# A change to a kernel

A Trainium2 kernel in raw Bass. Each change is traced through the code before it is run; then its result is given, and at the end why.

## The inputs

From the reference program:

~~~python
kernel_name = 'mk_sandwich_d2_jaxref_r8_893c63'
~~~

The reference program's inputs, by name, type and shape:

~~~text
L0_attn_x: float32 [4, 512, 256]
L0_attn_A_log: float32 [256, 16]
L0_attn_D: float32 [256]
L0_attn_W_xproj: float32 [96, 256]
L0_attn_W_dt: float32 [256, 64]
L0_attn_b_dt: float32 [256]
L0_ffn_gamma: float32 [256]
L0_ffn_beta: float32 [256]
L0_ffn_weight: float32 [256, 256]
L0_ffn_bias: float32 [256]
L0_ffn_alpha: float32 [256]
L1_attn_W_delta: float32 [256, 128]
L1_attn_W_dt: float32 [128, 256]
L1_attn_b_dt: float32 [256]
L1_attn_W_B: float32 [256, 16]
L1_attn_W_C: float32 [256, 16]
L1_attn_A_log: float32 [256, 16]
L1_attn_D: float32 [256]
L1_ffn_gate_w: float32 [16, 256]
L1_ffn_w1: float32 [16, 176, 256]
L1_ffn_w2: float32 [16, 256, 176]
L1_ffn_w3: float32 [16, 176, 256]
L1_ffn_sw1: float32 [352, 256]
L1_ffn_sw2: float32 [256, 352]
L1_ffn_sw3: float32 [352, 256]
~~~

## The kernel

This version passes the check below. Parts that the changes do not touch are left out, as marked.

~~~python
import concourse.bass as bass
from concourse import mybir
from contextlib import ExitStack
F32 = mybir.dt.float32
BF16 = mybir.dt.bfloat16
U32 = mybir.dt.uint32
ALU = mybir.AluOpType
ACT = mybir.ActivationFunctionType
AX = mybir.AxisListType
P = 128
D = 256
H = D // P
BATCH, SEQ = 4, 512
T = BATCH * SEQ
C = T // P
CQ = 4
# ... lines 17 to 22 stand in the diff
IR = INTER - P
SR = 2 * INTER - 2 * P
EPS = 1e-5
STEPS = BATCH * N
STATE_RING, ABAR_RING, CREP_RING, V_RING, B_RING = 4, 4, 4, 4, 2
PAIR = 2 * N
UNIT = P // 2
UNIT_BITS = 6
UNITS = 2 * T // UNIT + E - 1
# ... lines 32 to 35 left out
PERIOD = 8
SUM_LAG = 3
INVERSE_AT = 7
# ... lines 39 to 45 stand in the diff
        def sb(name, shape, dt=F32):
            return ctx.enter_context(nc.sbuf_tensor(name, shape, dt))
        def sem(name):
            return ctx.enter_context(nc.semaphore(name))
        X = sb("residual", [P, C, D])
        tok_a = sb("tok_a", [P, C, D])
        feat_a = sb("feat_a", [P, H, T])
        arena = sb("arena", [P, 3 * H * T // 1])
        dtT = arena[:, 0:H * T].rearrange("p (h t) -> p h t", h=H)
        uT = arena[:, H * T:2 * H * T].rearrange("p (h t) -> p h t", h=H)
        state = arena[:, 2 * H * T:2 * H * T + STATE_RING * H * SEQ].rearrange("p (r t) -> p r t", r=STATE_RING)
# ... lines 57 to 59 left out
        d_diag = uT[:, 0, 0:H * P].rearrange("p (h d) -> p h d", h=H)
        ring_end = (CREP_RING + 2 * H) * SEQ
        rings = sb("rings", [P, ring_end + 2 * T])
        crep = rings[:, 0:CREP_RING * SEQ].rearrange("p (r t) -> p r t", r=CREP_RING)
        bcT = rings[0:2 * N, ring_end:ring_end + T]
        v_ring = rings[:, ring_end:ring_end + V_RING * CQ * D].rearrange("p (r c d) -> p r c d", r=V_RING, c=CQ)
        dtpT = rings[:, ring_end + T:ring_end + 2 * T]
        bc_rows = [dtpT[RANK[0]:RANK[0] + 2 * N, :], bcT]
# ... lines 68 to 73 left out
        ident = sb("ident", [P, P])
        b_tok = sb("b_tok", [P, C, N])
        ident_bf = sb("ident_bf", [P, P], BF16)
# ... lines 77 to 84 stand in the diff
        fw_signT = sb("fw_signT", [P, H, D], BF16)
        gatew_sb = sb("gatew_sb", [P, H, E])
        upper_sb = sb("upper_sb", [P, P])
        ones = sb("ones", [P, P])
# ... lines 89 to 115 left out
        inv_p = [(inv_p0[0], slice(0, C // 2)), (inv_p0[1], slice(C // 2, C)), (inv_p1, slice(0, C))]
# ... lines 117 to 156 left out
        silu = late[:, 0:2 * INTER].rearrange("p (k i) -> p k i", k=2)
        gated = late[:, 2 * INTER:6 * INTER].rearrange("p (k i) -> p k i", k=2)
        gatedT = late[:, 6 * INTER:].rearrange("p (k a t) -> p k a t", k=2, a=4)
# ... lines 160 to 175 stand in the diff
        ld_ident, ld_ffn, ld_gate, ld_w13, ld_w2, stored = (
            sem(n) for n in ("ld_ident", "ld_ffn", "ld_gate", "ld_w13", "ld_w2", "stored"))
        ld_x = [sem(f"ld_x{q}") for q in range(Q)]
        ld_win, ld_dt, ld_ssm = ([sem(f"{n}{l}") for l in range(2)] for n in ("ld_win", "ld_dt", "ld_ssm"))
# ... lines 180 to 184 left out
        tr_ready, tr_copied = sem("tr_ready"), sem("tr_copied")
        d_ready = sem("d_ready")
        ftr_ready, ftr_copied = sem("ftr_ready"), sem("ftr_copied")
# ... lines 188 to 200 stand in the diff
        bc_copied, btok_ready, btok_copied = sem("bc_copied"), sem("btok_ready"), sem("btok_copied")
        utr_ready, utr_copied = sem("utr_ready"), sem("utr_copied")
        c_stored = [sem(f"c_stored{q}") for q in range(Q)]
# ... lines 204 to 210 left out
        fsign_in, fsign_out, fwT_ready, fwT_copied = (
            sem(n) for n in ("fsign_in", "fsign_out", "fwT_ready", "fwT_copied"))
# ... lines 213 to 226 left out
        y_loaded = [[sem(f"y_loaded{k}{q}") for q in range(Q)] for k in range(2)]
        rows_added = sem("rows_added")
        weights_ready, mix_ready, mixed = sem("weights_ready"), sem("mix_ready"), sem("mixed")
# ... lines 230 to 237 stand in the diff
            ("b_cols", 0), ("log", 2), ("pre", 3), ("u_turn", 0), ("log", 3), ("decays", 0), ("u_turn", 1), ("decays", 1),
            ("u_turn", 2), ("u_turn", 3)]
        tensor_first = [
            ("turn", 0), ("proj", 0), ("turn", 1), ("pre", 0), ("proj", 1), ("turn", 2), ("pre", 1), ("proj", 2), ("turn", 3),
            ("pre", 2), ("proj", 3), ("pre", 3), ("dt", 0), ("b_cols", 1), ("u_turn", 0), ("u_turn", 1), ("u_turn", 2)]
        vector_middle = [
# ... lines 244 to 265 stand in the diff
                       ("x_stat", 1), ("turn", 2), ("x_stat", 2), ("turn", 3), ("x_stat", 3), ("x_norm", 0)]
        tensor_last = [("turn", 0), ("turn", 1), ("gate", 0), ("turn", 2), ("gate", 1), ("turn", 3), ("gate", 2), ("gate", 3)]
        pool_last = [("y_add", 0), ("y_add", 1), ("y_add", 2), ("y_add", 3)]
# ... lines 269 to 272 left out
        mix_part = [slice(0, CQ), slice(CQ, 2 * CQ), slice(2 * CQ, 3 * CQ), slice(3 * CQ, 3 * CQ + 2), slice(3 * CQ + 2, C)]
# ... lines 274 to 276 left out
            return mixed_in[c // CQ][c % CQ // 2][:, c % 2 * D:(c % 2 + 1) * D]
        def last_y(c):
            return ysum_of[c // CQ % 2][c % CQ // 2][:, c % 2 * D:(c % 2 + 1) * D]
# ... lines 280 to 285 stand in the diff
            return ((mom_y, std_y, rstd_y) if name[0] == "y" and l == 1 else (mom_r, std_r, rstd_r) if name[0] == "r" else
                    (mom, std, rstd))
        block = ctx.enter_context(nc.Block())
        @block.sync
        def _(sp):
            def load_x(q):
                g = slice(q * CQ, (q + 1) * CQ)
                sp.dma_start(X[:, g, :], x.rearrange("(c p) d -> p c d", p=P)[:, g, :]).then_inc(ld_x[q], 16)
# ... lines 294 to 300 stand in the diff
            load_ssm(0)
            for q in range(2, Q):
                load_x(q)
            sp.dma_start(fw_sb[:, :, :], weight.rearrange("(h p) d -> p h d", p=P)).then_inc(ld_ffn, 16)
            for dst, src in ((gamma_sb, gamma), (beta_sb, beta), (bias_sb, bias), (alpha_sb, alpha)):
                sp.dma_start(dst[:, :], src).then_inc(ld_ffn, 16)
            for l in range(2):
                sp.dma_start(a_sb[l][:, :, :], a_log[l].rearrange("(h p) n -> p h n", p=P)).then_inc(ld_ssm[l], 16)
                sp.dma_start(dskip_sb[l][:, :], d_skip[l]).then_inc(ld_ssm[l], 16)
            load_ssm(1)
            sp.dma_start(gatew_sb[:, :, :], gate_wt.rearrange("(h p) e -> p h e", p=P)).then_inc(ld_gate, 16)
            sp.dma_start(upper_sb[:, :], upper).then_inc(ld_gate, 16)
            sp.dma_start(counts_sb[:, :], counts.partition_broadcast(P)).then_inc(ld_gate, 16)
            sp.dma_start(row_sb[:, :], row_id).then_inc(ld_gate, 16)
            def store_c(l):
                for q in range(Q):
                    t = slice(q * SEQ, (q + 1) * SEQ)
                    sp.wait_ge(bc_copied if l else proj_copied, q + 1)
                    sp.dma_start(c_rows[l][:, t], bc_rows[l][N:2 * N, t]).then_inc(c_stored[q], 16)
            def load_c(l, s):
                b, n = batch_state(s)
                if n == 0:
                    sp.wait_ge(c_stored[b], 16 * (l + 1))
                if s >= CREP_RING or l:
                    sp.wait_ge(hc_ready, l * STEPS + s + 1 - CREP_RING)
                sp.dma_start(crep[:, s % CREP_RING, :], c_rows[l][n, b * SEQ:(b + 1) * SEQ].partition_broadcast(P))\
# ... lines 327 to 331 left out
            for s in range(STEPS):
                load_c(1, s)
                if s == 0:
                    sp.wait_ge(dt_ready, 2 * BATCH * H)
                if s % 2 == 0:
                    for e in range(s // 2 * ES // (STEPS // 2), (s // 2 + 1) * ES // (STEPS // 2)):
                        sp.dma_start(w13_sb[:, :, e, :], w13[e].rearrange("(h p) i -> p h i", p=P)).then_inc(ld_w13, 16)
            sp.wait_ge(state_free, 2 * STEPS)
            sp.dma_start(w2a[:, E:ES, :], w2s[0:2 * P, :].rearrange("(k p) d -> p k d", p=P)).then_inc(ld_w2, 16)
            sp.dma_start(w2_last, w2s[2 * P:2 * INTER, :]).then_inc(ld_w2, 16)
            sp.dma_start(w2a[:, 0:E, :], w2[:, 0:P, :].rearrange("e p d -> p e d")).then_inc(ld_w2, 16)
            sp.dma_start(w2b[:, 0:E, :], w2[:, P:2 * P, :].rearrange("e p d -> p e d")).then_inc(ld_w2, 16)
            for q in range(Q):
                g = slice(q * CQ, (q + 1) * CQ)
                sp.wait_ge(rows_normed, (q + 1) * CQ)
                sp.dma_start(x_rows.rearrange("(p c) d -> p c d", p=P)[:, g, :], tok_a[:, g, :]).then_inc(rows_stored, 16)
            for k in range(Y_RING):
                sp.wait_ge(y_stored[k], 16 * len(range(k, TILES, Y_RING)))
            for q in range(Q):
                for k in range(2):
                    first = TILES * P + k * T
                    sp.dma_start(y_k[k][:, q * CQ:(q + 1) * CQ, :],
                                 y_tok[first:first + T, :].rearrange("(p c) d -> p c d", p=P)[:, q * CQ:(q + 1) * CQ, :]).then_inc(y_loaded[k][q], 16)
            for c in (*range(0, CQ, 2), *range(2 * CQ, 3 * CQ, 2), *range(CQ, 2 * CQ, 2), *range(3 * CQ, C, 2)):
                if c < 2 * CQ:
                    sp.wait_ge(sum_ready, c // 2 + 1)
                else:
                    sp.wait_ge(out_ready, c // 2 + 1 - CQ)
                sp.dma_start(out.rearrange("(c p) d -> p c d", p=P)[:, c:c + 2, :], X[:, c:c + 2, :]).then_inc(stored, 16)
            sp.wait_ge(stored, 16 * C // 2)
        @block.vector
        def _(dve):
# ... lines 364 to 366 left out
            def done(ins, times=1):
                steps[0] += times
                return ins.then_inc(dve_done, 1)
            def settle():
                dve.wait_ge(dve_done, steps[0])
# ... lines 372 to 385 left out
            def scale(name, q):
# ... lines 387 to 391 left out
            def y_shift(g):
                done(dve.scalar_tensor_tensor(shift[:, g], mom[:, g, 0], -1.0, rstd[:, g], ALU.mult, ALU.mult))
                settle()
                dve.scalar_tensor_tensor(shift[:, g], shift[:, g], 1.0, kept[:, g], ALU.mult, ALU.add).then_inc(scale_ready, 1)
            def keep():
                done(dve.scalar_tensor_tensor(kept[:, :], mom_y[:, :, 0], 1.0, rstd_y[:, :], ALU.mult, ALU.mult))
                done(dve.scalar_tensor_tensor(shift[:, :], mom_r[:, :, 0], 1.0, rstd_r[:, :], ALU.mult, ALU.mult))
                settle()
                done(dve.tensor_tensor(kept[:, :], kept[:, :], shift[:, :], ALU.add))
                settle()
                done(dve.scalar_tensor_tensor(kept[:, :], kept[:, :], -1.0, mean_in[:, :], ALU.mult, ALU.subtract))
# ... lines 403 to 409 left out
            def softmax_sums():
                dve.wait_ge(sm_out, 1)
                done(dve.tensor_reduce(row[:, :], gates[:, :, 0:E], AX.X, ALU.add))
                settle()
                done(dve.reciprocal(row[:, :], row[:, :]))
                settle()
                dve.tensor_tensor(weights, weights, row[:, :].unsqueeze(2).to_broadcast([P, C, 2]), ALU.mult)\
                   .then_inc(weights_ready, 1)
            def stage(name, q, l):
                g = slice(q * CQ, (q + 1) * CQ)
                t = slice(q * SEQ, (q + 1) * SEQ)
                k = l * Q + q
                if name == "x_stat":
# ... lines 423 to 425 left out
                    elif l == 1:
                        stat(x_of, q, r_added, q * CQ)
                    else:
                        stat(x_of, q, y_added, (Q + q) * CQ)
                elif name == "x_norm" and l < 2:
# ... lines 431 to 433 left out
                    else:
                        scale(name, q)
                        if use_act(q):
                            return
                    for c in range(q * CQ, (q + 1) * CQ):
                        dve.tensor_scalar(tok_a[:, c, :], X[:, c, :], mom[:, c, 0:1], rstd[:, c:c + 1], ALU.subtract,
                                          ALU.mult).then_inc(norm_ready, 1)
                elif name == "b_cols":
                    if q == 1:
                        b_columns(l)
                        if l == 0:
                            for i in range(2):
# ... lines 446 to 476 stand in the diff
                elif name == "y_stat":
                    if q >= 2:
                        dve.wait_ge(state_free, l * STEPS - (Q - 1 - q))
                        stat(last_y, q, into=moments(name, l)[0])
                elif name == "y_add":
# ... lines 482 to 486 left out
                elif name == "f_norm" and q < 2:
                    dve.wait_ge(std_ready, stat_of[q])
                    for c in range(q * CQ, (q + 1) * CQ):
                        dve.tensor_scalar(tok_a[:, c, :], X[:, c, :], mom[:, c, 0:1], rstd[:, c:c + 1], ALU.subtract,
# ... lines 491 to 503 stand in the diff
                    dve.wait_ge(std_ready, stat_of[q])
                    for c in range(q * CQ, (q + 1) * CQ):
                        dve.scalar_tensor_tensor(X[:, c, :], f_out(c), rstd_r[:, c:c + 1], X[:, c, :], ALU.mult, ALU.add)\
                           .then_inc(r_added, 1)
                elif name == "pick":
                    n = 1 if q < 2 else 2
                    g = slice(q * CQ, (q + n) * CQ)
# ... lines 511 to 513 left out
                    settle()
                    for c in range(q * CQ, (q + n) * CQ):
                        done(dve.max(top8[:, c, :], gates[:, c, 0:E]))
                    settle()
                    for c in range(q * CQ, (q + n) * CQ):
                        done(dve.max_index(top8i[:, c, :], top8[:, c, :], gates[:, c, 0:E]))
                    settle()
                    done(dve.tensor_copy(top2[:, g, :], top8i[:, g, 0:2]))
                    settle()
# ... lines 523 to 527 left out
                    settle()
                    dve.tensor_tensor(picked[:, g, :], onehot[0][:, g, :], onehot[1][:, g, :], ALU.add).then_inc(onehot_ready, 1)
# ... lines 530 to 533 left out
            def b_columns(l):
                dve.wait_ge(btok_ready, l + 1)
                dve.tensor_copy(b_tok[:, :, :], bank[0][:, :].rearrange("p (c k) -> p c k", c=C)[:, :, 0:N])\
# ... lines 537 to 554 left out
            def scan(l):
# ... lines 556 to 558 left out
                for s in range(STEPS):
# ... lines 560 to 564 left out
                    if s < STEPS - 1:
                        dve.tensor_tensor_scan(h_s, decay_s.rearrange("p h t -> p (h t)"), both[s % B_RING][:, :],
                                               0.0, ALU.mult, ALU.add).then_inc(h_ready, 1)
                    else:
                        dve.tensor_tensor_scan(h_s[:, 0:SEQ], decay_s[:, 0], bank[s % B_RING * H][:, :],
                                               0.0, ALU.mult, ALU.add).then_inc(half_scanned, 1)
                        dve.tensor_tensor_scan(h_s[:, SEQ:H * SEQ], decay_s[:, 1], bank[s % B_RING * H + 1][:, :],
                                               0.0, ALU.mult, ALU.add).then_inc(h_ready, 1)
# ... lines 573 to 671 left out
            def token_rows():
# ... lines 673 to 678 left out
                dve.tensor_tensor(dest[:, :], inv_sb[:, :], spare_sb[:, :], ALU.add).then_inc(rows_ready, 1)
# ... lines 680 to 683 left out
                dve.tensor_scalar(token[:, :], token[:, :], T - 1, None, ALU.bitwise_and).then_inc(rows_ready, 1)
# ... lines 685 to 738 left out
            for name, q in combine:
                if name in ("m_add0", "m_add1"):
# ... lines 741 to 745 left out
                    for c in range(q * CQ, (q + 1) * CQ):
                        dve.scalar_tensor_tensor(f_moe[:, c, :], y_k[k][:, c, :], weights[:, c, k:k + 1], f_moe[:, c, :],
                                                 ALU.mult, ALU.add).then_inc(rows_added, 1)
# ... lines 749 to 766 left out
                else:
                    for c in range(mix_part[q].start, mix_part[q].stop, 2):
                        dve.wait_ge(m_normed, c + 2)
                        dve.tensor_tensor(X[:, c:c + 2, :], X[:, c:c + 2, :], f_moe[:, c:c + 2, :], ALU.add).then_inc(out_ready, 1)
        @block.scalar
        def _(act):
            roots, logs, norms, y_root = [0], [0], [0], {}
            def inverse_root(g, of=(mom, std, rstd), n=1, twice=False, signal=std_ready):
# ... lines 775 to 777 left out
                act.activation(logarithm[:, g], variance[:, g, 1], ACT.Ln, bias=eps2_sb[:, 0:1] if twice else eps_sb[:, 0:1],
                               scale=1.0 + EPS if twice else 1.0).then_inc(log_var_ready, 1)
                logs[0] += 1
                act.wait_ge(log_var_ready, logs[0])
                act.activation(result[:, g], logarithm[:, g], ACT.Exp, scale=-0.5).then_inc(signal, n)
# ... lines 783 to 799 left out
            def row_norm(c):
                act.wait_ge(x_scaled, c // CQ + 1)
                act.activation(tok_a[:, c, :], X[:, c, :], ACT.Copy, scale=x_scale[:, c:c + 1]).then_inc(rows_normed, 1)
            def stage(name, q, l):
                g = slice(q * CQ, (q + 1) * CQ)
                t = slice(q * SEQ, (q + 1) * SEQ)
                k = l * Q + q
                if name in ("x_stat", "y_stat", "f_stat", "r_stat", "m_stat"):
                    if name == "x_stat" and l == 2:
# ... lines 809 to 813 left out
                    if (name, q, l) == ("x_stat", Q - 1, 2):
                        act.preload_act_table_set("silu_and_others")
                elif name in ("y_add", "f_norm", "m_norm") or name == "x_norm" and l == 1 and use_act(q):
                    normalise(name, q, l)
                elif name == "f_mm":
                    if q == 0:
                        act.wait_ge(bias_ready, 1)
                    for h in range(H):
                        act.wait_ge(ffn_ready, q * H + h + 1)
                        act.activation(feat_a[:, h, t], bank[4 + h][:, :], ACT.Identity, scale=alpha_sb[:, h:h + 1],
                                       bias=scaled_bias[:, h:h + 1]).then_inc(scaled, 1)
                elif name == "turn":
                    for h in range(H):
                        act.wait_ge(tr_ready, k * H + h + 1)
                        act.activation(feat_a[:, h, t], turn_bank[l][h][:, :], ACT.Copy).then_inc(tr_copied, 1)
                elif name == "proj":
                    act.wait_ge(proj_ready, 2 * k + 1 - Q if l else k + 1)
                    r = RANK[1] if l else RANK[0] + 2 * N
                    act.activation(dtpT[0:r, t], bank[0][0:r, :], ACT.Copy).then_inc(proj_copied, 1)
                elif name == "bc":
                    act.wait_ge(proj_ready, 2 * k + 2 - Q)
                    act.activation(bcT[:, t], bank[1][0:2 * N, :], ACT.Copy).then_inc(bc_copied, 1)
                elif name == "b_cols":
                    if l == 0 and q == 0:
                        for i in range(2):
                            act.wait_ge(ld_ssm[i], 32)
                            act.activation(a_sb[i][:, :, :], a_sb[i][:, :, :], ACT.Exp).then_inc(a_exp_ready, 1)
# ... lines 841 to 862 stand in the diff
                        act.activation(fw_signT[:, :, :], bank[1][:, 0:D].bitcast(BF16).rearrange("p (h d) -> p h d", h=H),
                                       ACT.Copy).then_inc(fwT_copied, 1)
                    for j in range(2):
                        act.wait_ge(utr_ready, k * 2 + j + 1)
                        act.activation(tok_a[:, q * CQ + 2 * j:q * CQ + 2 * j + 2, :],
                                       u_bank[l][j][:, :].rearrange("p (c d) -> p c d", c=2), ACT.Copy).then_inc(utr_copied, 1)
# ... lines 869 to 876 left out
                elif name == "decays":
                    decays(l, 2 * q)
                elif name == "f_turn":
                    if q == 0:
                        act.wait_ge(ld_ffn, 80)
                    for h in range(H):
                        act.wait_ge(ftr_ready, q * H + h + 1)
                        act.activation(a_signT[:, h, t], bank[2 + h][:, :], ACT.Sign, scale=gamma_sb[:, h:h + 1],
                                       bias=beta_sb[:, h:h + 1]).then_inc(ftr_copied, 1)
                elif name == "softmax":
                    act.wait_ge(sm_in, 1)
                    act.activation(gates[:, :, :], gates[:, :, :], ACT.Exp).then_inc(sm_out, 1)
                elif name == "x_norm" and l == 2:
                    for c in range(q * CQ, (q + 1) * CQ):
                        row_norm(c)
            def decays(l, s):
                b, n = batch_state(s)
                if n == 0:
                    act.wait_ge(a_ready, l + 1)
                    act.wait_ge(dt_ready, (l * BATCH + b + 2) * H)
                if s >= ABAR_RING:
                    act.wait_ge(h_ready, l * STEPS + s + 2 - ABAR_RING)
                for h in range(H):
                    steps_of = dtT[:, h, b * SEQ:(b + 2) * SEQ].rearrange("p (r t) -> p r t", r=2)
                    act.activation(abar_pair[s // 2 % 2][:, :, h, h:], steps_of[:, :, h:], ACT.Exp,
                                   scale=a_sb[l][:, h, n:n + 1]).then_inc(abar_ready, 1)
# ... lines 903 to 927 left out
            def first_norms(l):
                inverse_root(slice(0, 2 * CQ), moments("y", l), 2)
                if l == 2:
                    act.wait_ge(std_ready, roots[0])
                    act.activation(minus_rstd[:, :], rstd[:, 0:2 * CQ], ACT.Copy, scale=-1.0).then_inc(minus_ready, 1)
                    act.wait_ge(minus_ready, 1)
                    for c in range(2 * CQ):
                        act.activation(shift[:, c:c + 1], mom[:, c, 0:1], ACT.Identity, scale=minus_rstd[:, c:c + 1],
                                       bias=kept[:, c:c + 1]).then_inc(shift_ready, 1)
# ... lines 937 to 1011 left out
            for name, q in combine[1:]:
                stage(name, q, 2)
        @block.gpsimd
        def _(pool):
            def product(l):
                for s in range(STEPS):
                    pool.wait_ge(crep_loaded[s % CREP_RING], 16 * (l * STEPS // CREP_RING + s // CREP_RING + 1))
                    if s == STEPS - 1:
                        pool.wait_ge(half_scanned, l + 1)
                        h_first = state[:, s % STATE_RING, 0:SEQ]
                        pool.tensor_tensor(h_first, h_first, crep[:, s % CREP_RING, :], ALU.mult).then_inc(half_ready, 1)
                        pool.wait_ge(h_ready, l * STEPS + s + 1)
                        h_second = state[:, s % STATE_RING, SEQ:H * SEQ]
# ... lines 1025 to 1028 left out
                    c_row = crep[:, s % CREP_RING, :].unsqueeze(1).to_broadcast([P, H, SEQ])
                    pool.tensor_tensor(h_both, h_both, c_row, ALU.mult).then_inc(hc_ready, 1)
            def stage(name, q, l):
                g = slice(q * CQ, (q + 1) * CQ)
                if name == "y_add":
                    if l == 1 and q == 2:
                        pool.wait_ge(g_first, 2 * CQ)
# ... lines 1036 to 1050 stand in the diff
            product(1)
            for name, q in pool_last:
                stage(name, q, 2)
# ... lines 1054 to 1069 left out
            for c in range(0, 2 * CQ, 2):
                pool.wait_ge(m_normed, c + 2)
                pool.tensor_tensor(X[:, c:c + 2, :], X[:, c:c + 2, :], f_moe[:, c:c + 2, :], ALU.add).then_inc(sum_ready, 1)
        @block.tensor
        def _(pe):
            idle_turns = {("turn", 0): 20, ("turn", 1): 22, ("gate", 0): 2, ("turn", 2): 4, ("gate", 1): 2, ("turn", 3): 4}
            y_two_read = [False]
            turns_behind_u = [22, 14, 4]
            def stay_busy(n, spare):
                for j in range(n):
                    pe.transpose(spare[:, j % CQ * P:(j % CQ + 1) * P], ident[:, :], ident[:, :])
            def stage(name, q, l):
                t = slice(q * SEQ, (q + 1) * SEQ)
                k = l * Q + q
                if l == 2 and (name, q) in idle_turns:
                    stay_busy(idle_turns[name, q], bank[5 if y_two_read[0] else 3])
                if name == "turn":
# ... lines 1087 to 1100 left out
                    if k:
                        pe.wait_ge(tr_copied, k * H)
# ... lines 1103 to 1107 left out
                elif name == "proj":
                    r = RANK[l]
                    if q == 0:
                        pe.wait_ge(ld_win[l], 16)
                        if l:
                            pe.wait_ge(r_added, (Q - 1) * CQ)
                    if k:
                        pe.wait_ge(proj_copied, k)
                    if k > Q:
                        pe.wait_ge(bc_copied, k - Q)
                    pe.wait_ge(tr_copied, (k + 1) * H)
                    for j, (lo, hi) in enumerate([(0, r), (r, r + 2 * N)] if l else [(0, r + 2 * N)]):
                        for h in range(H):
                            ins = pe.matmul(bank[j][0:hi - lo, :], win_sb[l][:, h, lo:hi], feat_a[:, h, t],
# ... lines 1122 to 1139 stand in the diff
                elif name == "dt" and l == 0 and q == 0:
                    weight_turns()
                elif name == "gate":
                    if q == 0:
                        pe.wait_ge(ld_gate, 64)
                    pe.wait_ge(tr_copied, (k + 1) * H)
                    for j in range(CQ):
                        c = q * CQ + j
                        for h in range(H):
                            ins = pe.matmul(logits[q][:, j, :], feat_a[:, h, c * P:(c + 1) * P], gatew_sb[:, h, :],
# ... lines 1150 to 1155 stand in the diff
                        if q:
                            pe.wait_ge(utr_copied, (k - 1) * 2 + j + 1)
                        for i in range(2):
                            c = q * CQ + 2 * j + i
                            for h in range(H):
                                ins = pe.transpose(u_bank[l][j][:, (i * H + h) * P:(i * H + h + 1) * P],
# ... lines 1162 to 1168 stand in the diff
                        pe.wait_ge(ftr_copied, q * H)
                    for h in range(H):
                        for j in range(CQ):
# ... lines 1172 to 1185 left out
                elif name == "f_back":
# ... lines 1187 to 1189 left out
                    elif q:
                        pe.wait_ge(r_added, (q - 1) * CQ)
# ... lines 1192 to 1198 left out
            def scan(l):
                base = l * STEPS
                def inputs(s):
                    pe.wait_ge(v_ready, base + s + 1)
                    if s >= B_RING:
                        pe.wait_ge(h_ready, base + s + 1 - B_RING)
                    for h in range(H):
                        for j in range(CQ):
                            o = both[s % B_RING][:, h * SEQ + j * P:h * SEQ + (j + 1) * P]
# ... lines 1208 to 1215 left out
                def total(s):
# ... lines 1217 to 1230 left out
                    for h in range(H):
                        if s == STEPS - 1:
                            pe.wait_ge(hc_ready, base + s + 1) if h else pe.wait_ge(half_ready, l + 1)
                        for j in range(CQ):
                            ins = pe.matmul(y_part(b, j, h), state[:, s % STATE_RING, h * SEQ + j * P:h * SEQ + (j + 1) * P],
                                            ident[:, :], start=n == 0 and h == 0 and j % 2 == 0, stop=n == N - 1, is_transpose=True,
                                            skip_group_check=True)
# ... lines 1238 to 1246 stand in the diff
                    if s == 1:
                        stage("u_turn", Q - 1, l)
                    if s >= SUM_LAG:
# ... lines 1250 to 1259 left out
            def b_columns(l):
                pe.wait_ge(bc_copied if l else proj_copied, Q)
                lo = 0 if l else RANK[0]
                for c in range(C):
                    ins = pe.transpose(bank[0][:, c * 2 * N:(c + 1) * 2 * N], bc_rows[l][:, c * P:(c + 1) * P],
                                       ident[lo:lo + 2 * N, lo:lo + 2 * N])
                ins.then_inc(btok_ready, 1)
            pe.wait_ge(ld_ident, 16)
            stay_busy(16, bank[5])
            for name, q in tensor_first:
                stage(name, q, 0)
            scan(0)
            for name, q in tensor_middle:
                stage(name, q, 1)
            scan(1)
            for name, q in tensor_last:
                stage(name, q, 2)
# ... lines 1277 to 1280 left out
            def turn(k):
                pe.transpose(bank[2 + k][:, 0:P], gated[:, k, 0:P], ident[:, :])
                return pe.transpose(bank[2 + k][0:IR, P:2 * P], gated[:, k, P:INTER], ident[:, :])
            token_halves = [slice(0, UNIT), slice(UNIT, P)]
# ... lines 1285 to 1294 left out
            def unit_experts():
                pe.wait_ge(units_in, 1)
                pe.matmul(work[0][:, C * E:C * E + P], ones[:, :], unit_diag[:, :], start=True, stop=True).then_inc(units_turned, 1)
# ... lines 1298 to 1381 left out
            def pair_step(at, j):
                if 2 * j + 2 < TILES:
                    turn_rows(at, j)
                for i in (2 * j, 2 * j + 1):
                    pe.wait_ge(tgated_ready, at(i + 1))
                    turn(i % 2).then_inc(tgT_ready, 1)
# ... lines 1388 to 1413 left out
class Tile:
# ... lines 1415 to 1424 left out
    def slice(self, i):
        return slice(i, i + 1) if self.m is None else bass.ds(self.m * PERIOD + i, 1)
# ... lines 1427 to 1437 left out
def kernel(**inputs):
    import numpy as np
# ... lines 1440 to 1442 left out
    i = {k: np.asarray(v) for k, v in inputs.items()}
    sw1, sw3 = (i[f"L1_ffn_{n}"].reshape(ES - E, INTER, D) for n in ("sw1", "sw3"))
    w1, w3 = (np.concatenate([i[f"L1_ffn_{n}"], s]) for n, s in (("w1", sw1), ("w3", sw3)))
    arrays = {
        "x": i["L0_attn_x"].reshape(T, D),
        "eye": np.eye(P, dtype=np.float32),
        "a_log0": i["L0_attn_A_log"], "a_log1": i["L1_attn_A_log"],
# ... lines 1450 to 1457 stand in the diff
        "counts": np.concatenate([np.arange(E), np.arange(TILES),
                                  np.arange(E * C) % C != 0, np.arange(P)]).astype(np.float32),
        "row_id": np.array([[p, TILES + p * C // P, TILES + T // P + p * C // P, *(p * C % P + np.arange(C))] for p in range(P)],
                           np.float32),
        "w13": np.concatenate([w1, w3], axis=1).transpose(0, 2, 1), "w2": np.pad(i["L1_ffn_w2"].transpose(0, 2, 1), ((0, 0), (0, 2 * P - INTER), (0, 0))),
        "w2s": i["L1_ffn_sw2"].T,
    }
# ... lines 1465 to 1471 stand in the diff
    ap["x_rows"] = nc.dram_tensor("x_rows", (T, D), F32, kind="Internal").ap()
    ap["y_tok"] = nc.dram_tensor("y_tok", ((TILES + 2 * C) * P, D), F32, kind="Internal").ap()
    sandwich_kernel(nc, **ap)
    r = launch(nc, [arrays], core_ids=[0])
    return r.results[0]["out"].reshape(BATCH, SEQ, D)
~~~

## The check

Each version is built for the chip and then run in the instruction-level simulator with its race detector on. The run must end, and the outputs must be finite and agree with the reference within bounds. A version can fail by a data race, a semaphore race, a deadlock, NaN or inf, wrong values, a read of memory that it has not written, or a refusal by the build. The simulator fills memory that was never written with NaN and refuses most reads of bytes that still belong to an earlier tile. The race detector takes semaphore waits and drains, with what follows from them, as order. Queue order serves between TensorE's matmuls and transposes, except in the row-tile case below; on another engine it does not order a compute instruction's write after an earlier compute instruction's read, whatever the distance. It also counts as data races, when nothing orders them, two engines on one PSUM bank and 32-partition quadrant, reads included; two matmuls from different row tiles of one tiling mode into one bank and quadrant; and two Pool instructions in which different Q7 cores both read or both write the same 16 partitions, the cores being counted from each operand's start partition. A wait on an engine's compute instruction covers its earlier compute instructions. Most reads of SBUF or PSUM bytes last written under another tensor's name are refused, padding included.

## Change 1, to the kernel above

~~~diff
--- before.py
+++ after.py
@@ -17,6 +17,7 @@
 Q = C // CQ
 N = 16
 RANK = (64, 128)
+PRE_ROWS = (64 + 2 * 16 + 1, 128)
 E = 16
 ES = 18
 INTER = 176
@@ -39,7 +40,7 @@
 SHARED_FIRST = 12
 PAIRS = TILES // 2
 UNROLLED = 7
-def sandwich_kernel(nc, x, eye, a_log, d_skip, w_in, w_dt, b_dt, gamma, beta, weight, bias, alpha,
+def sandwich_kernel(nc, x, eye, a_log, d_skip, w_in, w_dt, b_dt1, gamma, beta, weight, bias, alpha,
                     gate_wt, upper, counts, w13, w2, w2s, row_id, c_rows, x_rows, y_tok, out):
     ctx = ExitStack()
     with ctx:
@@ -77,8 +78,7 @@
         a_sb = [sb(f"a_sb{l}", [P, H, N]) for l in range(2)]
         dskip_sb = [sb(f"dskip_sb{l}", [P, H]) for l in range(2)]
         win_sb = [sb(f"win_sb{l}", [P, H, RANK[l] + 2 * N]) for l in range(2)]
-        wdt_sb = [sb(f"wdt_sb{l}", [RANK[l], D]) for l in range(2)]
-        bdt_sb = [sb(f"bdt_sb{l}", [P, H]) for l in range(2)]
+        wdt_sb = [sb(f"wdt_sb{l}", [PRE_ROWS[l], D]) for l in range(2)]
         gamma_sb, beta_sb, bias_sb, alpha_sb = (sb(f"{n}_sb", [P, H]) for n in ("gamma", "beta", "bias", "alpha"))
         fw_sb = sb("fw_sb", [P, H, D])
         fw_sign = sb("fw_sign", [P, H, D], BF16)
@@ -160,16 +160,20 @@
         abar_pair = [x.rearrange("p (r h t) -> p r h t", r=2, h=H) for x in
                      (rings[:, CREP_RING * SEQ:ring_end], late[:, 0:2 * H * SEQ])]
         early = w13_sb[:, :, :, :].rearrange("p h e i -> p (h e i)")
+        one_row = early[:, 0:SEQ]
+        b_row = early[:, SEQ:SEQ + D]
         a_signT = early[:, C * D:3 * C * D // 2].bitcast(BF16).rearrange("p (h t) -> p h t", h=H)
         w_buf = early[:, 2 * C * D:3 * C * D].rearrange("p (h t) -> p h t", h=H)
         both = [ctx.enter_context(nc.psum_tensor(f"both{i}", [P, H * SEQ], F32)) for i in range(B_RING)]
         bank = [both[i // H][:, i % H * SEQ:(i % H + 1) * SEQ] for i in range(H * B_RING)]
-        bank += [ctx.enter_context(nc.psum_tensor(f"bank{i}", [P, 512], F32)) for i in range(H * B_RING, 8)]
+        pairs = both + [ctx.enter_context(nc.psum_tensor(f"pair{i}", [P, H * SEQ], F32)) for i in range(B_RING, 4)]
+        bank += [pairs[i // H][:, i % H * SEQ:(i % H + 1) * SEQ] for i in range(H * B_RING, 8)]
+        pre_pair = [[pairs[1], pairs[2]], [pairs[1], pairs[3]]]
         ysum = bank[4:6]
         ysum_of = [bank[4:6], bank[6:8]]
         work = bank[6:8]
         turn_bank = [work, bank[4:6], bank[0:2]]
-        u_bank = [bank[4:6], bank[6:8]]
+        u_bank = [bank[6:8], bank[4:6]]
         f_bank = [bank[0:2], bank[6:8]]
         mixed_in = [None, None, bank[6:8], bank[4:6]]
         logits = [b[:, 0:CQ * E].rearrange("p (c e) -> p c e", c=CQ) for b in bank[2:2 + Q]]
@@ -188,13 +192,14 @@
         y_normed, x_normed, m_normed, y_added, r_added = (
             sem(n) for n in ("y_normed", "x_normed", "m_normed", "y_added", "r_added"))
         bias_ready = sem("bias_ready")
-        g_first, relu_ready = sem("g_first"), sem("relu_ready")
+        g_first = sem("g_first")
+        ones_ready, pre_free = sem("ones_ready"), sem("pre_free")
         g_normed, x_scaled, rows_normed = sem("g_normed"), sem("x_scaled"), sem("rows_normed")
         scaled, ftok_ready = sem("scaled"), sem("ftok_ready")
         proj_ready, proj_copied = sem("proj_ready"), sem("proj_copied")
-        pre_ready, pre_used = sem("pre_ready"), sem("pre_used")
-        exp_ready, w_ready, err_ready, ln_ready = (
-            sem(n) for n in ("exp_ready", "w_ready", "err_ready", "ln_ready"))
+        pre_ready, abs_ready = sem("pre_ready"), sem("abs_ready")
+        exp_ready, near_ready, lost0_ready, lost_ready, head_ready, ln_ready = (
+            sem(n) for n in ("exp_ready", "near_ready", "lost0_ready", "lost_ready", "head_ready", "ln_ready"))
         dt_ready, u_ready, u0_ready, edge_ready = sem("dt_ready"), sem("u_ready"), sem("u0_ready"), sem("edge_ready")
         half_scanned, half_ready = sem("half_scanned"), sem("half_ready")
         a_exp_ready, a_ready = sem("a_exp_ready"), sem("a_ready")
@@ -230,8 +235,8 @@
         inverse_in, inverse_ready, rows_ready = sem("inverse_in"), sem("inverse_ready"), sem("rows_ready")
         sum_ready, out_ready = sem("sum_ready"), sem("out_ready")
         vector_first = [
-            ("x_stat", 0), ("x_norm", 0), ("x_stat", 1), ("x_norm", 1), ("x_stat", 2), ("x_norm", 2), ("x_stat", 3), ("err", 0),
-            ("x_norm", 3), ("ffn", 0), ("err", 1), ("dt", 0), ("err", 2), ("dt", 1), ("b_cols", 1), ("err", 3), ("dt", 2), ("dt", 3)]
+            ("x_stat", 0), ("x_norm", 0), ("x_stat", 1), ("x_norm", 1), ("x_stat", 2), ("x_norm", 2), ("x_stat", 3), ("near", 0),
+            ("x_norm", 3), ("dt", 0), ("ffn", 0), ("near", 1), ("dt", 1), ("near", 2), ("dt", 2), ("b_cols", 1), ("near", 3), ("dt", 3)]
         scalar_first = [
             ("x_stat", 0), ("x_stat", 1), ("turn", 0), ("x_stat", 2), ("proj", 0), ("turn", 1), ("pre", 0), ("x_stat", 3),
             ("proj", 1), ("turn", 2), ("log", 0), ("pre", 1), ("proj", 2), ("turn", 3), ("log", 1), ("pre", 2), ("proj", 3),
@@ -244,22 +249,23 @@
             ("y_stat", 2), ("y_stat", 3), ("y_add", 2), ("f_stat", 0), ("f_stat", 1), ("y_add", 3), ("f_norm", 0), ("f_norm", 1),
             ("f_stat", 2), ("f_norm", 2), ("f_stat", 3), ("r_stat", 0), ("r_add", 0), ("f_norm", 3), ("x_stat", 0), ("r_stat", 1),
             ("x_norm", 0), ("r_add", 1), ("r_stat", 2), ("x_stat", 1), ("r_add", 2), ("x_norm", 1), ("r_stat", 3), ("x_stat", 2),
-            ("r_add", 3), ("x_stat", 3), ("x_norm", 2), ("relu", 0), ("x_norm", 3), ("err", 0), ("relu", 1), ("dt", 0), ("err", 1),
-            ("relu", 2), ("dt", 1), ("err", 2), ("relu", 3), ("b_cols", 1), ("dt", 2), ("err", 3), ("dt", 3)]
+            ("r_add", 3), ("x_stat", 3), ("x_norm", 2), ("near", 0), ("x_norm", 3), ("dt", 0), ("near", 1), ("dt", 1), ("near", 2),
+            ("b_cols", 1), ("dt", 2), ("near", 3), ("dt", 3)]
         scalar_middle = [
             ("y_stat", 2), ("y_add", 2), ("y_stat", 3), ("f_stat", 0), ("f_stat", 1), ("y_add", 3), ("f_turn", 0), ("f_stat", 2),
             ("f_mm", 0), ("f_turn", 1), ("f_norm", 2), ("f_stat", 3), ("r_stat", 0), ("f_mm", 1), ("f_turn", 2), ("f_norm", 3),
             ("x_stat", 0), ("f_mm", 2), ("r_stat", 1), ("f_turn", 3), ("x_norm", 0), ("f_mm", 3), ("r_stat", 2), ("turn", 0), ("x_stat", 1),
             ("x_norm", 1), ("proj", 0), ("r_stat", 3), ("x_stat", 2), ("bc", 0), ("turn", 1), ("x_stat", 3), ("pre", 0), ("proj", 1),
-            ("exp", 0), ("bc", 1), ("turn", 2), ("pre", 1), ("log", 0), ("exp", 1), ("proj", 2), ("bc", 2), ("turn", 3), ("log", 1),
-            ("pre", 2), ("exp", 2), ("proj", 3), ("bc", 3), ("pre", 3), ("log", 2), ("exp", 3), ("decays", 0), ("u_turn", 0),
-            ("u_turn", 1), ("log", 3), ("decays", 1), ("u_turn", 2), ("u_turn", 3)]
+            ("exp", 0), ("bc", 1), ("turn", 2), ("log", 0), ("pre", 1), ("exp", 1), ("proj", 2), ("bc", 2), ("turn", 3), ("log", 1),
+            ("pre", 2), ("exp", 2), ("proj", 3), ("bc", 3), ("log", 2), ("pre", 3), ("exp", 3), ("decays", 0), ("log", 3), ("u_turn", 0),
+            ("u_turn", 1), ("decays", 1), ("u_turn", 2), ("u_turn", 3)]
         tensor_middle = [
             ("f_turn", 0), ("f_mm", 0), ("f_turn", 1), ("f_back", 0), ("f_mm", 1), ("f_turn", 2), ("f_back", 1), ("f_mm", 2),
             ("f_turn", 3), ("f_back", 2), ("f_mm", 3), ("turn", 0), ("f_back", 3), ("proj", 0), ("turn", 1), ("pre", 0), ("proj", 1),
             ("turn", 2), ("pre", 1), ("proj", 2), ("turn", 3), ("pre", 2), ("proj", 3), ("pre", 3), ("b_cols", 1), ("u_turn", 0),
             ("u_turn", 1), ("u_turn", 2)]
-        pool_middle = [("y_add", q) for q in range(Q)] + [("dt", q) for q in range(Q)]
+        pool_first = [("lost", 0), ("dt", 0), ("lost", 1), ("dt", 1), ("lost", 2), ("dt", 2), ("lost", 3), ("dt", 3)]
+        pool_middle = [("y_add", q) for q in range(Q)] + pool_first
         vector_last = [("y_stat", 2), ("y_stat", 3), ("y_add", 2), ("y_add", 3), ("x_stat", 0), ("x_stat", 1),
                        ("x_stat", 2), ("pick", 0), ("x_stat", 3), ("pick", 1)]
         scalar_last = [("y_stat", 2), ("y_stat", 3), ("y_add", 2), ("turn", 0), ("y_add", 3), ("x_stat", 0), ("turn", 1),
@@ -280,6 +286,8 @@
         def norm_of(name):
             return {"y_add": (tok_a, tok_a, y_normed), "f_norm": (tok_a, X, g_normed),
                     "x_norm": (tok_a, X, x_normed), "m_norm": (f_moe, f_moe, m_normed)}[name]
+        def pre_half(l, q, h):
+            return pre_pair[l][q % 2][:, h * SEQ:(h + 1) * SEQ]
         def f_out(c):
             return f_bank[c // CQ % 2][c % CQ // 2][:, c % 2 * D:(c % 2 + 1) * D]
         def moments(name, l):
@@ -294,7 +302,8 @@
             def load_ssm(l):
                 sp.dma_start(win_sb[l][:, :, :], w_in[l].rearrange("(h p) r -> p h r", p=P)).then_inc(ld_win[l], 16)
                 sp.dma_start(wdt_sb[l][:, :], w_dt[l]).then_inc(ld_dt[l], 16)
-                sp.dma_start(bdt_sb[l][:, :], b_dt[l]).then_inc(ld_dt[l], 16)
+                if l:
+                    sp.dma_start(b_row, b_dt1).then_inc(ld_dt[l], 16)
             load_x(0)
             sp.dma_start(ident[:, :], eye).then_inc(ld_ident, 16)
             load_x(1)
@@ -446,31 +455,28 @@
                                 ssm_weights(i)
                 elif name == "ffn":
                     ffn_weights()
-                elif name == "err":
-                    for h in range(H):
-                        i = k * H + h + 1
-                        dve.wait_ge(exp_ready, i)
-                        dve.tensor_scalar(w_buf[:, h, t], uT[:, h, t], 1.0, None, ALU.add).then_inc(w_ready, 1)
-                    for h in range(H):
-                        i = k * H + h + 1
-                        dve.wait_ge(w_ready, i)
-                        dve.scalar_tensor_tensor(uT[:, h, t], w_buf[:, h, t], -1.0, uT[:, h, t], ALU.add,
-                                                 ALU.subtract).then_inc(err_ready, 1)
-                    if l:
-                        dve.wait_ge(relu_ready, (q + 1) * H)
-                    for h in range(H):
-                        dve.wait_ge(err_ready, k * H + h + 1)
-                        done(dve.tensor_tensor(dtT[:, h, t], dtT[:, h, t], uT[:, h, t], ALU.subtract))
+                elif name == "near":
+                    if k == Q:
+                        keep()
+                    dve.wait_ge(exp_ready, k + 1)
+                    dve.tensor_scalar(dtT[:, :, t], uT[:, :, t], 1.0, -1.0, ALU.add, ALU.add).then_inc(near_ready, 1)
+                    dve.wait_ge(near_ready, k + 1)
+                    dve.tensor_tensor(dtT[:, 0, t], uT[:, 0, t], dtT[:, 0, t], ALU.subtract).then_inc(lost0_ready, 1)
                 elif name == "dt":
                     if q == Q - 1:
                         dve.wait_ge(utr_copied, l * Q * 2 + 2)
                         for h in range(H):
                             dve.tensor_scalar(d_diag[:, h, :], ident[:, :], dskip_sb[l][:, h:h + 1], None, ALU.mult)\
                                .then_inc(d_ready, 1)
-                    settle()
                     for h in range(H):
-                        dve.wait_ge(ln_ready, k * H + h + 1)
-                        dve.tensor_tensor(dtT[:, h, t], dtT[:, h, t], w_buf[:, h, t], ALU.add).then_inc(dt_ready, 1)
+                        dve.wait_ge(lost_ready if h else lost0_ready, k + 1)
+                        dve.scalar_tensor_tensor(dtT[:, h, t], pre_half(l, q, h), 0.0, dtT[:, h, t], ALU.max, ALU.add)\
+                           .then_inc(head_ready if h == 0 else pre_free, 1)
+                    dve.wait_ge(ln_ready, k + 1)
+                    dve.wait_ge(head_ready, k + 1)
+                    dve.tensor_tensor(dtT[:, 0, t], dtT[:, 0, t], w_buf[:, 0, t], ALU.add).then_inc(dt_ready, 1)
+                    dve.wait_ge(pre_free, k + 1)
+                    dve.tensor_tensor(dtT[:, 1, t], dtT[:, 1, t], w_buf[:, 1, t], ALU.add).then_inc(dt_ready, 1)
                     for h in range(H - 1):
                         dve.wait_ge(dt_ready, k * H + h + 1)
                         dve.tensor_tensor(uT[:, h, t], dtT[:, h, t], feat_a[:, h, t], ALU.mult).then_inc(u0_ready, 1)
@@ -491,13 +497,6 @@
                                           ALU.mult).then_inc(g_first, 1)
                 elif name == "f_norm":
                     scale(name, q)
-                elif name == "relu":
-                    if k == Q:
-                        keep()
-                    for h in range(H):
-                        dve.wait_ge(pre_used, k * H + h + 1)
-                        dve.tensor_scalar(dtT[:, h, t], bank[2 + h][:, :], bdt_sb[l][:, h:h + 1], 0.0, ALU.add, ALU.max)\
-                           .then_inc(relu_ready, 1)
                 elif name == "r_stat":
                     stat(f_out, q, ftok_ready, q * 2, 2, mom_r)
                 elif name == "r_add":
@@ -841,22 +840,15 @@
                         act.wait_ge(fsign_in, 2)
                         act.activation(fw_sign[:, :, :], fw_sb[:, :, :], ACT.Sign).then_inc(fsign_out, 1)
                 elif name == "pre":
-                    if q == 0:
-                        act.wait_ge(ld_dt[l], 32)
                     for h in range(H):
                         act.wait_ge(pre_ready, k * H + h + 1)
-                        if l == 0:
-                            act.activation(dtT[:, h, t], bank[2 + h][:, :], ACT.Relu, bias=bdt_sb[l][:, h:h + 1])
-                        act.activation(uT[:, h, t], bank[2 + h][:, :], ACT.Abs, bias=bdt_sb[l][:, h:h + 1])\
-                           .then_inc(pre_used, 1)
+                        act.activation(uT[:, h, t], pre_half(l, q, h), ACT.Abs).then_inc(abs_ready, 1)
                 if name == ("exp" if l else "pre"):
-                    for h in range(H):
-                        act.wait_ge(pre_used, k * H + h + 1)
-                        act.activation(uT[:, h, t], uT[:, h, t], ACT.Exp, scale=-1.0).then_inc(exp_ready, 1)
+                    act.wait_ge(abs_ready, (k + 1) * H)
+                    act.activation(uT[:, :, t], uT[:, :, t], ACT.Exp, scale=-1.0).then_inc(exp_ready, 1)
                 if name == "log":
-                    for h in range(H):
-                        act.wait_ge(err_ready, k * H + h + 1)
-                        act.activation(w_buf[:, h, t], w_buf[:, h, t], ACT.Ln).then_inc(ln_ready, 1)
+                    act.wait_ge(exp_ready, k + 1)
+                    act.activation(w_buf[:, :, t], uT[:, :, t], ACT.Ln, bias=ones[:, 0:1]).then_inc(ln_ready, 1)
                 elif name == "u_turn":
                     if l == 0 and q == 0:
                         act.wait_ge(fwT_ready, 1)
@@ -1036,15 +1028,22 @@
                     for c in range(q * CQ, (q + 1) * CQ):
                         pool.wait_ge(y_normed, (l - 1) * C + c + 1)
                         pool.tensor_tensor(X[:, c, :], X[:, c, :], tok_a[:, c, :], ALU.add).then_inc(y_added, 1)
+                elif name == "lost":
+                    k = l * Q + q
+                    t = slice(q * SEQ, (q + 1) * SEQ)
+                    pool.wait_ge(near_ready, k + 1)
+                    pool.tensor_tensor(dtT[:, H - 1, t], uT[:, H - 1, t], dtT[:, H - 1, t], ALU.subtract).then_inc(lost_ready, 1)
                 elif name == "dt":
                     k = l * Q + q
                     t = slice(q * SEQ, (q + 1) * SEQ)
                     pool.wait_ge(dt_ready, (k + 1) * H)
                     pool.tensor_tensor(uT[:, H - 1, t], dtT[:, H - 1, t], feat_a[:, H - 1, t], ALU.mult).then_inc(u_ready, 1)
+            pool.memset(dtpT[PRE_ROWS[0] - 1:PRE_ROWS[0], :], 1.0).then_inc(ones_ready, 1)
+            pool.memset(one_row, 1.0).then_inc(ones_ready, 1)
             for decay in abar_pair:
                 pool.memset(decay[:, :, H - 1, 0:1], 0.0).then_inc(edge_ready, 1)
-            for q in range(Q):
-                stage("dt", q, 0)
+            for name, q in pool_first:
+                stage(name, q, 0)
             product(0)
             for name, q in pool_middle:
                 stage(name, q, 1)
@@ -1122,18 +1121,22 @@
                                             start=h == 0, stop=h == H - 1)
                         ins.then_inc(proj_ready, 1)
                 elif name == "pre":
-                    pe.wait_ge(proj_copied, k + 1)
                     if q == 0:
-                        pe.wait_ge(ld_dt[l], 32)
+                        pe.wait_ge(ld_dt[l], 16 * (l + 1))
+                        pe.wait_ge(ones_ready, 2)
                         if l:
                             pe.wait_ge(ftr_copied, Q * H)
-                    if k:
-                        pe.wait_ge(pre_used, k * H)
-                    if k > Q:
-                        pe.wait_ge(relu_ready, q * H)
+                    elif q == 1 and l:
+                        pe.wait_ge(r_added, Q * CQ)
+                    elif q >= 2:
+                        pe.wait_ge(pre_free, k - 1)
+                    if l:
+                        for h in range(H):
+                            pe.matmul(pre_half(l, q, h), b_row[:, h * P:(h + 1) * P], one_row, start=True, stop=False)
+                    pe.wait_ge(proj_copied, k + 1)
                     for h in range(H):
-                        pe.matmul(bank[2 + h][:, :], wdt_sb[l][:, h * P:(h + 1) * P], dtpT[0:RANK[l], t],
-                                  start=True, stop=True).then_inc(pre_ready, 1)
+                        pe.matmul(pre_half(l, q, h), wdt_sb[l][:, h * P:(h + 1) * P], dtpT[0:PRE_ROWS[l], t],
+                                  start=l == 0, stop=True).then_inc(pre_ready, 1)
                 elif name == "b_cols":
                     if q == 1:
                         b_columns(l)
@@ -1150,6 +1153,8 @@
                                             start=h == 0, stop=h == H - 1)
                     ins.then_inc(gate_ready, 1)
                 elif name == "u_turn":
+                    if q == 0:
+                        pe.wait_ge(tr_copied, (l + 1) * Q * H)
                     pe.wait_ge(u0_ready, k + 1)
                     pe.wait_ge(u_ready, k + 1)
                     for j in range(2):
@@ -1162,7 +1167,9 @@
                                                    uT[:, h, c * P:(c + 1) * P], ident[:, :])
                         ins.then_inc(utr_ready, 1)
                     if q < len(turns_behind_u):
-                        stay_busy(turns_behind_u[q], bank[5 if l else 7])
+                        if l == 0 and q == 0:
+                            pe.wait_ge(fwT_copied, 1)
+                        stay_busy(turns_behind_u[q], bank[1])
                 elif name == "f_turn":
                     pe.wait_ge(g_normed, (q - 1) * CQ) if q >= 2 else pe.wait_ge(g_first, (q + 1) * CQ)
                     if q:
@@ -1238,9 +1245,7 @@
                     ins.then_inc(state_free, 1)
                 if l == 0:
                     pe.wait_ge(fwT_copied, 1)
-                pe.wait_ge(pre_used, (l + 1) * BATCH * H)
-                if l:
-                    pe.wait_ge(relu_ready, BATCH * H)
+                pe.wait_ge(pre_free, l * BATCH + BATCH - 1)
                 pe.wait_ge(utr_copied, l * Q * 2 + 4)
                 for s in range(STEPS):
                     inputs(s)
@@ -1450,8 +1455,8 @@
         "d_skip0": i["L0_attn_D"].reshape(H, P).T, "d_skip1": i["L1_attn_D"].reshape(H, P).T,
         "w_in0": i["L0_attn_W_xproj"].T,
         "w_in1": np.concatenate([i["L1_attn_W_delta"], i["L1_attn_W_B"], i["L1_attn_W_C"]], axis=1),
-        "w_dt0": i["L0_attn_W_dt"].T, "w_dt1": i["L1_attn_W_dt"],
-        "b_dt0": i["L0_attn_b_dt"].reshape(H, P).T, "b_dt1": i["L1_attn_b_dt"].reshape(H, P).T,
+        "w_dt0": np.concatenate([np.pad(i["L0_attn_W_dt"].T, ((0, 2 * N), (0, 0))), i["L0_attn_b_dt"].reshape(1, D)]),
+        "w_dt1": i["L1_attn_W_dt"], "b_dt1": np.pad(i["L1_attn_b_dt"].reshape(1, D), ((0, P - 1), (0, 0))),
         "weight": i["L0_ffn_weight"],
         **{n: i[f"L0_ffn_{n}"].reshape(H, P).T for n in ("gamma", "beta", "bias", "alpha")},
         "gate_wt": i["L1_ffn_gate_w"].T, "upper": np.triu(np.ones((P, P), np.float32), 1),
@@ -1465,7 +1470,7 @@
     arrays = {k: np.ascontiguousarray(v) for k, v in arrays.items()}
     nc = bacc.Bacc("TRN2", target_bir_lowering=False, num_devices=1)
     ap = {k: nc.dram_tensor(k, v.shape, mb.dt.from_np(v.dtype), kind="ExternalInput").ap() for k, v in arrays.items()}
-    for k in ("a_log", "d_skip", "w_in", "w_dt", "b_dt"):
+    for k in ("a_log", "d_skip", "w_in", "w_dt"):
         ap[k] = [ap.pop(f"{k}{l}") for l in range(2)]
     ap["out"] = nc.dram_tensor("out", (T, D), F32, kind="ExternalOutput").ap()
     ap["c_rows"] = [nc.dram_tensor(f"c_rows{l}", (N, T), F32, kind="Internal").ap() for l in range(2)]
~~~

### Trace

1. The hunks, in order.
- `PRE_ROWS = (97, 128)`; argument `b_dt1`; `wdt_sb[0]` becomes [97, 256]; `bdt_sb` goes.
- `one_row = early[:, 0:512]`, `b_row = early[:, 512:768]`, both inside `w13_sb`.
- PSUM: banks 4 to 7 become halves of `pair2`, `pair3`. `pre_pair`: layer 0 uses banks 2,3 (even q) and 4,5 (odd q); layer 1 uses 2,3 and 6,7. `u_bank` becomes 6,7 (layer 0) and 4,5 (layer 1).
- New semaphores: `ones_ready`, `pre_free`, `abs_ready`, `near_ready`, `lost0_ready`, `lost_ready`, `head_ready`.
- Stage lists: "near" replaces "err" and "relu"; Pool gains "lost".
- `load_ssm`: `ld_dt[0]` reaches 16, `ld_dt[1]` 32.
- VectorE "near" and "dt" rewritten; ScalarE Abs per h, Exp and Ln over both h.
- Pool: "lost", two memsets.
- TensorE: "pre" waits and bias matmuls; "u_turn" waits; `stay_busy` into bank 1; scan start on `pre_free`.
- Host: `w_dt0` gains 32 zero rows and a bias row; `b_dt1` padded to [128, 256].

2. Is the arithmetic kept? With e = exp(-|x|): "near" writes (e+1)-1, then e minus that, the rounding loss. "dt" adds max(x,0) and ln(e+1). The old code formed relu - ((w-1) - e) + ln(w), the same sum. Layer 0 contracts 97 rows: rows 64 to 95 of `dtpT` hold B and C against zero weights, written by "proj" with `r = RANK[0] + 2 * N` = 96; row 96 is the memset of ones against the bias row. Layer 1 contracts 128 partitions of `one_row` against `b_row`, nonzero only in row 0. The two `start=True` matmuls go to separate banks, so neither clears the other's bits. `ones[:, 0:1]` is read by Ln; its writer is left out.

3. Are the new operands written first? `pe.wait_ge(ones_ready, 2)` at q = 0 covers both memsets; `ld_dt` thresholds 16 and 32 match the DMA counts. Layer 1 "proj" overwrites row 96 only after layer 0's "pre" reads, through `proj_ready` behind them in the TensorE queue. `a_signT` starts at `C * D` = 4096, `w_buf` at 8192, clear of columns 0 to 767. The `w13_sb` loads follow `sp.wait_ge(dt_ready, 2 * BATCH * H)` = 16, which follows `pre_ready` for k = 7 through Abs, Exp and `ln_ready`. The memset on partition 96 starts on a quadrant boundary. PSUM stays at 8 banks, now four tensors of two banks.

4. Do two engines meet on a pre bank? ScalarE reads it in Abs; VectorE reads it in "dt" after `lost0_ready`, which follows `near_ready`, `exp_ready`, and `act.wait_ge(abs_ready, (k + 1) * H)`. Ordered. Reuse: q = 2 waits `pre_free >= k - 1`; for k = 2 that is 1, the h = 1 read of "dt" 0, which covers the earlier h = 0 read. For k = 7 it is 6, "dt" k = 5, same pair 6,7. Layer 0 "pre" 1 into 4,5: only `stay_busy(16, bank[5])` precedes it, on TensorE. Layer 1 "pre" 0 into 2,3 waits `ftr_copied` 8; scan(0) reads of those banks end before `state_free`. Layer 1 "pre" 1 into 6,7 waits `r_added` 16, the last `f_out` read.

5. Deadlock in layer 0? TensorE "pre" 2 needs VectorE "dt" 0, which needs `ln_ready` only after its `pre_free` increment, and Pool "lost" 0, which needs "near" 0. ScalarE "log" 0 follows "turn" 2, which needs "x_norm" 2, ahead of "near" 0 on VectorE. "x_norm" 3 needs ScalarE "x_stat" 3, just after "pre" 0. "pre" 3 needs "dt" 1: "near" 1 needs "pre" 1; Pool "lost" 1 follows Pool "dt" 0, needing "log" 0. "ffn" 0 waits are left out. In layer 1, "pre" 2 needs `pre_free` 5 from "dt" 0, behind "x_norm" 3, whose root comes before ScalarE "pre" 0; "pre" 3 needs "dt" 1, behind "exp" 1. No cycle appears.

6. The `uT` overwrite. Ln reads `uT[:, :, t]`; VectorE writes `uT[:, 0, t]` after its own `ln_ready` wait, and its own earlier read of `uT[:, 0]` is covered by the waits on `lost0_ready` and `dt_ready`. Pool writes `uT[:, 1, t]` after `dt_ready >= (k + 1) * H`, which follows `lost_ready` and `ln_ready`. The `dtT` chain near, lost, head, add has a wait at every link.

7. Scan start. `inputs(0)` writes banks 0,1 and `inputs(1)` banks 2,3. `pre_free >= l * 4 + 3` is "dt" q = 2, the last reader of 2,3. Bank 0 was read by VectorE `b_columns`, which precedes "dt" 3 in layer 0 and "dt" 2 in layer 1; `v_ready` comes from ScalarE, behind its wait on `btok_copied`.

8. `stay_busy` in bank 1. Layer 0: `fwT_copied` 1 closes the `fw_signT` read. Layer 1: "bc" 3 reads bank 1, and `b_columns(1)` on TensorE waits `bc_copied >= Q` before "u_turn" 0.

9. `u_bank` against pre banks. Layer 0 uses 6,7, last read by the "turn" copies; `tr_copied >= 8` closes that. Layer 1 uses 4,5, the same with 16. In scan, "u_turn" 3 runs at s = 1 and waits `utr_copied >= (k - 1) * 2 + j + 1`, reads of q = 2.

10. `ysum_of` against the rest. Batch sums go to 4,5 and 6,7. Layer 0: banks 4,5 were last read by VectorE "dt" 3 (pre q = 3). The scan-start wait covers only q = 2, but "u_turn" 3 at s = 1 waits `u0_ready >= 4` and `u_ready >= 4`, after "dt" 3, and `total` starts at s = 3. Closed. Banks 6,7 hold "u_turn" 3, copied by ScalarE after "decays" 1; the first sum there is batch 1's, likely behind those copies.

11. Layer 1: "u_turn" 3 now writes banks 4,5 and ScalarE copies them last in `scalar_middle`, after "decays" 1 (states 2,3). `total(0)` writes `y_part` of batch 0, presumably `ysum_of[0]` = 4,5, at s = 3. In the old code layer 0 had this same bank pairing (`u_bank[0]` = 4,5) and layer 1 did not. The printed wait `utr_copied >= l * Q * 2 + 4` = 12 covers q = 0,1 only; "u_turn" 3 waits up to 14. The copies 15 and 16 need a wait in `total`. One indirect chain: `total(0)` needs `hc_ready` 65, scan step 0, whose input `v` is built from `tok_a` of batch 0 only; `inputs(3)` waits `h_ready` for step 1, needing "decays" 0, not past the copies. Lines 1217 to 1230, the head of `total`, are left out, so whether its wait is written for both layers cannot be read.

12. Weighing. No printed line shows a certain fault, an illegal operand or an unwritten read. The riskiest printed access is VectorE's PSUM read in "dt" against the next "pre" matmul, closed by `pe.wait_ge(pre_free, k - 1)`. The open point is step 11, a possible race on banks 4,5 in layer 1 decided in omitted lines. On the printed lines the version is expected to pass.

Verdict before the run: it passes the check (chance of passing: 62 in 100).

### Result

The version failed with a data race.

~~~text
RaceCondition: Serialization hazard (Pool instruction with Q7 core 0 writing SBUF partitions 96-111 then Pool instruction with Q7 core 6 writing SBUF partitions 96-111): the earlier instruction is Pool instruction #5 and engine Pool is only synchronized with Pool instructions through #4 when the current instruction issues; two Q7 cores both reading, or both writing, the same 16 SBUF partitions at the same time can corrupt data and hang the Pool engine (seen on trn2 hardware). Make the Pool engine wait for the earlier instruction's completion before it issues the current one.
Earlier instruction:
I-4546 :  PL Memset out=[dt.float32@rings_set+792576:[[8192, 1], [1, 2048]]] mode=Const constant=1065353216  update:S[ones_ready]++1
Current instruction:
I-4547 :  PL Memset out=[dt.float32@w13_sb_set:[[12672, 128], [1, 512]]] mode=Const constant=1065353216  update:S[ones_ready]++1
~~~

## Trying a fix

The message names two memsets that change 1 puts side by side on Pool. The earlier, #5, is `pool.memset(dtpT[PRE_ROWS[0] - 1:PRE_ROWS[0], :], 1.0)`: 97 - 1 = 96, and 792576 counts rings elements, with 8192 as the row step. Cores are counted from the operand's start partition, so core 0 serves partitions 96-111 there. The current one, `pool.memset(one_row, 1.0)`, starts at partition 0 over 128 partitions, where core 6 serves 96-111. Pool is known to be done only through #4, so both cores may write those partitions at once, though the bytes differ. Step 3 checked only the quadrant start. A repair has to make Pool wait for #5 before its next instruction. Swapping the memsets would only move the clash to the `decay` memsets. The other printed Pool operands start at partition 0.

~~~diff
--- before.py
+++ after.py
@@ -1040,4 +1040,5 @@
                     pool.tensor_tensor(uT[:, H - 1, t], dtT[:, H - 1, t], feat_a[:, H - 1, t], ALU.mult).then_inc(u_ready, 1)
             pool.memset(dtpT[PRE_ROWS[0] - 1:PRE_ROWS[0], :], 1.0).then_inc(ones_ready, 1)
+            pool.wait_ge(ones_ready, 1)
             pool.memset(one_row, 1.0).then_inc(ones_ready, 1)
             for decay in abar_pair:
~~~

Pool now issues the `one_row` memset only after the row 96 memset has raised `ones_ready` to 1. The second increment is ordered after that wait, so the count of 2 that TensorE needs is unchanged and no cycle arises. Later Pool instructions are covered too. The remaining risk is a fault hidden so far: a left-out use of columns 0 to 767 of `w13_sb`, the writer of `ones`, or the banks 4,5 of step 11. Chance of passing: 73 in 100.

The patched version passed the check.

The run confirms that one wait cures the fault; the patched version was not run on a chip. It gives up only the overlap of the first two memsets, and the change stays whole. Three phrases need correcting. "A repair has to make Pool wait" is too strong: writing row 96 on another engine, with the readers' wait kept, would also remove this pair of Pool writes. "Step 3 checked only the quadrant start": it also checked the readers' wait and the later overwrite. Swapping "would only move the clash": the two memsets would still clash with each other.

## Why change 1 failed

The deciding rule stands in the check's description: two Pool instructions in which different Q7 cores write the same 16 partitions need an order, the cores being counted from each operand's start partition. The Trainium skill, "GPSIMD Engine Reference", states that consecutive Pool instructions are no barrier between cores. Before the change the Pool block opened with the `decay` memsets, and its printed operands all start at partition 0, so among the printed instructions each group of 16 partitions kept one core.

The trace in hindsight. Step 3 visited both memsets and asked about their readers ("`pe.wait_ge(ones_ready, 2)` at q = 0 covers both memsets"), the later overwrite of row 96 and legality ("The memset on partition 96 starts on a quadrant boundary"). It never compared the two adjacent Pool writes with each other, although the printed code shows their start partitions and no wait between them, and the check's description names this Q7 case.

Step 12 then claimed "No printed line shows a certain fault" and ranked the PSUM read in "dt" as riskiest. The possible race on banks 4,5 of step 11 involves lines that the patched version keeps unchanged, so the check found no fault there.

To carry over. When a change adds or moves a Pool compute instruction, or changes the start partition of its operand, count Q7 cores from each operand's start partition for it and for every Pool instruction that no wait or drain orders against it. Where different cores both write or both read one 16-partition group, even in different tensors, look for a wait by Pool, before the later one issues, on the semaphore of the earlier instruction or, if that is a compute instruction, of a Pool compute instruction between them, directly or through other engines' waits, or for a drain.
